# A change to a kernel

A Trainium2 kernel in raw Bass. Each change is traced through the code before it is run; then its result is given, and at the end why.

## The inputs

From the reference program:

~~~python
kernel_name = 'mk_macaron_d2_jaxref_r8_3252b5'
~~~

The reference program's inputs, by name, type and shape:

~~~text
L0_attn_x: float32 [16, 256, 128]
L0_attn_w_qkv: float32 [384, 128]
L0_attn_w_gated: float32 [128, 128]
L0_attn_w_proj: float32 [128, 128]
L0_attn_gn_weight: float32 [128]
L0_attn_gn_bias: float32 [128]
L0_ffn_rW1: float32 [128, 512]
L0_ffn_rb1: float32 [512]
L0_ffn_rW2: float32 [512, 512]
L0_ffn_rb2: float32 [512]
L0_ffn_rW3: float32 [512, 8]
L0_ffn_rb3: float32 [8]
L0_ffn_eW1: float32 [8, 128, 512]
L0_ffn_eb1: float32 [8, 512]
L0_ffn_eW2: float32 [8, 512, 128]
L0_ffn_eb2: float32 [8, 128]
L1_attn_w_qkv: float32 [384, 128]
L1_attn_w_proj: float32 [128, 128]
L1_attn_b_proj: float32 [128]
L1_ffn_wq: float32 [128, 128]
L1_ffn_wk: float32 [128, 128]
L1_ffn_wv: float32 [128, 128]
L1_ffn_wp: float32 [128, 128]
L1_ffn_wo: float32 [128, 128]
L1_ffn_ln1_g: float32 [128]
L1_ffn_ln1_b: float32 [128]
L1_ffn_ln2_g: float32 [128]
L1_ffn_ln2_b: float32 [128]
L1_ffn_sel_w: float32 [128, 32]
L1_ffn_keys: float32 [32, 128, 128]
L1_ffn_values: float32 [32, 128, 128]
~~~

## The kernel

This version passes the check below. Parts that the changes do not touch are left out, as marked.

~~~python
from contextlib import ExitStack
import numpy as np
import concourse.bass as bass
from concourse import mybir
F32 = mybir.dt.float32
F32R = mybir.dt.float32r
BF16 = mybir.dt.bfloat16
U32 = mybir.dt.uint32
ALU = mybir.AluOpType
ACT = mybir.ActivationFunctionType
AX = mybir.AxisListType
P = 128
B, T, C = 16, 256, 128
# ... lines 14 to 21 left out
ROWS = 96
# ... lines 23 to 34 left out
class Pool_:
# ... lines 36 to 46 left out
    def sem(self, name):
        self.sems.append(self.nc.alloc_semaphore(f"{self.tag}_{name}"))
        return self.sems[-1]
def steps(eng, first, last, step, lead=1, trail=1):
    s = first
    while s < first + lead or (last - trail - s + 1) % 2:
        step((s, s % 2))
        s += 1
    pairs = (last - trail - s + 1) // 2
    base = s
    with eng.Fori(0, pairs) as p:
        for q in (0, 1):
            step((p * 2 + (base + q), (base + q) % 2), inner=True)
    for s in range(base + 2 * pairs, last + 1):
        step((s, s % 2))
def is_first(s, at=0):
    return isinstance(s, int) and s == at
def within(s, first, last):
    return not isinstance(s, int) or first <= s <= last
def before(item, n=1):
    return (item[0] - n, (item[1] + n) % 2)
def after(item):
    return (item[0] + 1, (item[1] + 1) % 2)
def routed_ffn(nc, tag, x_sb, k, w):
    G, GT, NB = B // 2, 4, 2
    S = E0 * CAP
    SW, NW = 2 * CAP, E0 // 2
    W = GT * P
    x_g = x_sb[:, :, :].rearrange("p (g t) c -> p g t c", t=GT)
    with ExitStack() as ctx:
        a = Pool_(nc, ctx, tag)
        xn = a.sb("xn", [P, 2, GT, C])
        stats = a.sb("stats", [P, GT, 6])
        mv = a.sb("mv", [P, GT, 2])
        veps = a.sb("veps", [P, GT])
        rstd = a.sb("rstd", [P, GT])
        xt = a.sb("xt", [P, W])
        xt_hi, xt_lo = a.sb("xt_hi", [P, W], F32R), a.sb("xt_lo", [P, W], F32R)
        h1 = a.sb("h1", [P, KH, W])
        h1_hi, h1_lo = a.sb("h1_hi", [P, KH, W], F32R), a.sb("h1_lo", [P, KH, W], F32R)
        h2 = a.sb("h2", [P, KH, W])
        lg = a.sb("lg", [P, GT, E0])
        top = a.sb("top", [P, GT])
        ex = a.sb("ex", [P, GT, E0])
        den = a.sb("den", [P, GT])
        sc = a.sb("sc", [P, GT, E0])
        best = a.sb("best", [P, GT, 8])
        best_at = a.sb("best_at", [P, GT, 8], U32)
        best_f = a.sb("best_f", [P, GT, 2])
        eq = a.sb("eq", [P, GT, 2, E0])
        mask = a.sb("mask", [P, GT, E0], BF16)
        off = a.sb("off", [P, GT, E0])
        pos = a.sb("pos", [P, GT, E0])
        d = a.sb("d", [P, 2, GT * E0, CAP])
        g = a.sb("g", [P, 2, GT * E0, CAP])
        xd = a.sb("xd", [P, E0, NB, CAP])
        hh = w.shared[:, 0:E0 * KH * NB * CAP].rearrange("p (e j s) -> p e j s", e=E0, j=KH)
        eot = a.sb("eot", [P, NB, E0, CAP])
        eos = a.sb("eos", [ROWS, NB, NW, C])
        gts = a.sb("gts", [ROWS, GT, NW, P])
        ra = Ring(a.ps("ra", [P, 2, 512]), a.sem("ra_filled"), a.sem("ra_emptied"), 5, 2)
        rv = Ring(a.ps("rv", [P, 2, 512]), a.sem("rv_filled"), a.sem("rv_emptied"), 6, 2)
        ea = Ring(a.ps("ea", [P, 2, 512]), a.sem("ea_filled"), a.sem("ea_emptied"), 9, 2)
# ... lines 110 to 119 stand in the diff
            if w.load is not None:
                w.load(sp)
                w.load_positions(sp)
        ROUTE_H1 = ((ra, 1), (rv, 0), (ra, 2), (rv, 1))
        ROUTE_H2 = ((ra, 3), (rv, 2), (ra, 4), (rv, 3))
        @block.tensor
        def _(pe):
            def turn_x(it):
                pe.wait_ge(ra.emptied, ra.nth(it, 0))
                pe.wait_ge(xn_ready, it[0] * GT + GT)
                for t in range(GT):
                    mm = nc.tensor.transpose(ra.bank(it, 0)[:, t * P:(t + 1) * P], xn[:, it[1], t, :], k.ident)
                mm.then_inc(ra.filled, 1)
            def split_product(out, pairs):
                for j, ((w_hi, w_lo), (v_hi, v_lo)) in enumerate(pairs):
                    nc.tensor.matmul(out, w_hi, v_hi, start=(j == 0), stop=False)
                    nc.tensor.matmul(out, w_hi, v_lo, start=False, stop=False)
                    mm = nc.tensor.matmul(out, w_lo, v_hi, start=False, stop=(j == len(pairs) - 1))
                return mm
            def layer1(it, m):
                ring, n = ROUTE_H1[m]
                if m == 0:
                    pe.wait_ge(xt_ready, it[0] + 1)
                    if is_first(it[0]):
                        pe.wait_ge(w.router_lo_ready, 2)
                pe.wait_ge(ring.emptied, ring.nth(it, n))
                chunk = slice(m * P, (m + 1) * P)
                split_product(ring.bank(it, n), [((w.rw1_hi[:, chunk], w.rw1_lo[:, chunk]),
                                                  (xt_hi[:, :], xt_lo[:, :]))]).then_inc(ring.filled, 1)
            def layer2(it, m):
                ring, n = ROUTE_H2[m]
                if m == 0:
                    pe.wait_ge(h1_ready, it[0] * KH + KH)
                pe.wait_ge(ring.emptied, ring.nth(it, n))
                chunk = slice(m * P, (m + 1) * P)
                split_product(ring.bank(it, n), [((w.rw2_hi[:, j, chunk], w.rw2_lo[:, j, chunk]),
                                                  (h1_hi[:, j, :], h1_lo[:, j, :])) for j in range(KH)])\
                    .then_inc(ring.filled, 1)
            def logits(it, t):
                if t == 0:
                    pe.wait_ge(rv.emptied, rv.nth(it, 4))
                    pe.wait_ge(ra.emptied, ra.done(it, 4))
                    pe.wait_ge(rv.emptied, rv.done(it, 3))
                for j in range(KH):
                    mm = nc.tensor.matmul(rv.bank(it, 4)[:, t * E0:(t + 1) * E0],
                                          h2[:, j, t * P:(t + 1) * P], w.rw3[:, j, :],
                                          start=(j == 0), stop=(j == KH - 1))
                if t == GT - 1:
                    mm.then_inc(rv.filled, 1)
            def count(it):
                pe.wait_ge(rv.emptied, rv.nth(it, 5))
                pe.wait_ge(mask_step, it[0] + 1)
                for t in range(GT):
                    out = rv.bank(it, 5)[:, t * E0:(t + 1) * E0]
                    if t % TT:
                        nc.tensor.matmul(out, k.ones_bf, mask[:, t - 1, :], start=True, stop=False)
                    mm = nc.tensor.matmul(out, k.tri_bf, mask[:, t, :], start=(t % TT == 0), stop=True)
                mm.then_inc(rv.filled, 1)
            def slots(it):
                pe.wait_ge(d_ready, it[0] + 1)
                for b, ring in enumerate((ea, ev)):
# ... lines 181 to 210 left out
            def turn_slots(it):
                pe.wait_ge(ea.emptied, ea.done(it, 5))
                pe.wait_ge(ev.emptied, ev.done(it, 5))
                for b, ring in enumerate((ea, ev)):
# ... lines 215 to 219 left out
            def turn_weights(it):
                pe.wait_ge(g_ready, it[0] + 1)
# ... lines 222 to 237 left out
            def step(it, inner=False):
                r = it if within(it[0], 0, G - 1) else None
                e = before(it) if within(it[0], 1, G) else None
                if is_first(it[0]):
# ... lines 242 to 266 left out
                if within(it[0], 0, G - 2):
# ... lines 268 to 272 left out
                if is_first(it[0]):
                    pe.wait_ge(w.experts_loaded, w.experts_count)
            pe.wait_ge(k.loaded, k.loaded_count)
            steps(pe, 0, G, step, lead=1, trail=2)
        @block.scalar
        def _(act):
# ... lines 279 to 296 left out
                                                ACT.Relu, bias=w.eb1[:, e, j:j + 1])
                last.then_inc(ea.emptied, 1)
            def step(it, inner=False):
                r = it if within(it[0], 0, G - 1) else None
                e = before(it) if within(it[0], 1, G) else None
                if is_first(it[0]):
                    take_x(it)
                if r:
                    route_hidden(r, 0)
                    route_hidden(r, 1)
                if e:
                    act.wait_ge(ea.filled, ea.nth(e, 0))
                    nc.scalar.activation(xd[:, :, 0, :], ea.bank(e, 0)[:, 0:S].rearrange("p (e s) -> p e s", e=E0),
                                         ACT.Copy).then_inc(ea.emptied, 1)
                    hidden(e, 0)
                    hidden(e, 2)
                if r:
                    route_hidden(r, 2)
                if e:
                    hidden(e, 4)
                    hidden(e, 6)
                if r:
                    route_hidden(r, 3)
                if e:
                    act.wait_ge(ea.filled, ea.nth(e, 5))
                    for n in range(4):
                        last = nc.scalar.activation(eot[:, :, n, :], ea.bank(e, 5)[:, n * P:n * P + SW]
                                                    .rearrange("p (b s) -> p b s", b=NB), ACT.Identity,
                                                    bias=w.eb2[:, n:n + 1])
                    last.then_inc(ea.emptied, 1)
                if r and e:
                    softmax_exp(r)
                if within(it[0], 0, G - 2):
                    take_x(after(it))
                if e:
                    act.wait_ge(ea.filled, ea.nth(e, 6))
                    nc.scalar.activation(eos[0:SW, 0, :, :].rearrange("p v c -> p (v c)"), ea.bank(e, 6)[0:SW, :],
                                         ACT.Copy).then_inc(ea.emptied, 1)
                    for t in (0, 2):
                        act.wait_ge(ea.filled, ea.nth(e, 7 + t // 2))
                        nc.scalar.activation(gts[0:SW, t, :, :].rearrange("p v c -> p (v c)"),
                                             ea.bank(e, 7 + t // 2)[0:SW, :], ACT.Copy).then_inc(ea.emptied, 1)
                if r and not e:
                    softmax_exp(r)
                if is_first(it[0]):
                    act.wait_ge(padded, 2)
                    act.wait_ge(w.experts_loaded, w.experts_count)
            def softmax_exp(it):
                act.wait_ge(lg_ready, it[0] + 1)
                nc.scalar.activation(ex[:, :, :], lg[:, :, :], ACT.Exp).then_inc(ex_ready, 1)
            act.wait_ge(w.router_loaded, w.router_count)
            if w.load is not None:
                for hi, full in ((w.rw1_hi[:, :], w.rw1[:, :]), (w.rw2_hi[:, :, :], w.rw2[:, :, :])):
                    nc.scalar.activation(hi, full, ACT.Copy).then_inc(w.router_hi_ready, 1)
            steps(act, 0, G, step, lead=1, trail=2)
        @block.vector
        def _(dve):
            dve.sem_inc(rv.emptied, rv.banks)
# ... lines 355 to 360 stand in the diff
                nc.vector.memset(k.idle, 0.0)
                for t in range(GT):
                    last = nc.vector.bn_aggr(mv[:, t, :], stats[:, t, :])
                last.then_inc(ln_aggr, 1)
            def ln_apply(it):
                i = it[0]
                dve.wait_ge(ln_rstd, i + 1)
                for t in range(GT):
                    nc.vector.tensor_scalar(xn[:, it[1], t, :], x_g[:, i, t, :], mv[:, t, 0:1], rstd[:, t:t + 1],
                                            ALU.subtract, ALU.mult).then_inc(xn_ready, 1)
            def route_hidden(it, n):
                out, bias = ((h1, w.rb1), (h2, w.rb2))[n // 2]
                m = 1 + 2 * (n % 2)
                dve.wait_ge(rv.filled, rv.nth(it, n))
                if n < 2:
                    nc.vector.tensor_scalar(h1_hi[:, m, :], rv.bank(it, n), bias[:, m:m + 1], 0.0, ALU.add, ALU.max)
                nc.vector.tensor_scalar(out[:, m, :], rv.bank(it, n), bias[:, m:m + 1], 0.0,
                                        ALU.add, ALU.max).then_inc(rv.emptied, 1)
            def softmax_shift(it):
                i = it[0]
                dve.wait_ge(rv.filled, rv.nth(it, 4))
                nc.vector.tensor_tensor(lg[:, :, :], rv.bank(it, 4)[:, 0:GT * E0].rearrange("p (t e) -> p t e", t=GT),
                                        w.rb3[:, :].unsqueeze(1).to_broadcast([P, GT, E0]),
                                        ALU.add).then_inc(rv.emptied, 1)
                dve.wait_ge(rv.emptied, rv.done(it, 4))
                nc.vector.tensor_reduce(top[:, :], lg[:, :, :], AX.X, ALU.max).then_inc(top_ready, 1)
                dve.wait_ge(top_ready, i + 1)
                nc.vector.tensor_tensor(lg[:, :, :], lg[:, :, :], top[:, :].unsqueeze(2).to_broadcast([P, GT, E0]),
                                        ALU.subtract).then_inc(lg_ready, 1)
            def softmax_divide(it):
                i = it[0]
                dve.wait_ge(ex_ready, i + 1)
                nc.vector.tensor_reduce(den[:, :], ex[:, :, :], AX.X, ALU.add).then_inc(den_step, 1)
                dve.wait_ge(den_step, i * 2 + 1)
                nc.vector.reciprocal(den[:, :], den[:, :]).then_inc(den_step, 1)
                if not is_first(i):
                    dve.wait_ge(g_ready, i)
                dve.wait_ge(den_step, i * 2 + 2)
                nc.vector.tensor_tensor(sc[:, :, :], ex[:, :, :], den[:, :].unsqueeze(2).to_broadcast([P, GT, E0]),
                                        ALU.mult).then_inc(sc_ready, 1)
            def pick(it):
                i = it[0]
                dve.wait_ge(sc_ready, i + 1)
                nc.vector.memset(k.idle, 0.0)
                for t in range(GT):
                    last = nc.vector.max(best[:, t, :], sc[:, t, :])
                last.then_inc(best_step, 1)
                dve.wait_ge(best_step, i * 2 + 1)
                nc.vector.memset(k.idle, 0.0)
                for t in range(GT):
                    last = nc.vector.max_index(best_at[:, t, :], best[:, t, :], sc[:, t, :])
                last.then_inc(best_step, 1)
                dve.wait_ge(best_step, i * 2 + 2)
                nc.vector.tensor_copy(best_f[:, :, :], best_at[:, :, 0:2]).then_inc(bestf, 1)
            def mark(it):
                i = it[0]
                dve.wait_ge(bestf, i * 2 + 1)
                for n in range(2):
                    last = nc.vector.tensor_tensor(eq[:, :, n, :], k.iota8.unsqueeze(1).to_broadcast([P, GT, E0]),
                                                   best_f[:, :, n:n + 1].to_broadcast([P, GT, E0]), ALU.is_equal)
                last.then_inc(bestf, 1)
                dve.wait_ge(bestf, i * 2 + 2)
                nc.vector.tensor_tensor(mask[:, :, :], eq[:, :, 0, :], eq[:, :, 1, :], ALU.add).then_inc(mask_step, 1)
                dve.wait_ge(mask_step, i + 1)
                nc.vector.tensor_scalar(off[:, :, :], mask[:, :, :], -1000.0, 1000.0, ALU.mult, ALU.add)\
                    .then_inc(off_ready, 1)
            def place(it):
                i = it[0]
                dve.wait_ge(off_ready, i + 1)
# ... lines 430 to 433 left out
                nc.vector.tensor_tensor(d[:, it[1], :, :], k.iota40.unsqueeze(1).to_broadcast([P, GT * E0, CAP]),
                                        pos[:, :, :].rearrange("p t e -> p (t e)").unsqueeze(2)
                                        .to_broadcast([P, GT * E0, CAP]), ALU.is_equal).then_inc(d_ready, 1)
# ... lines 437 to 463 left out
            def step(it, inner=False):
                r = it if within(it[0], 0, G - 1) else None
                e = before(it) if within(it[0], 1, G) else None
                following = after(it) if within(it[0], 0, G - 2) else None
                if is_first(it[0]):
                    ln_measure(it)
                    ln_apply(it)
                    nc.vector.memset(eos[64:ROWS, :, :, :].rearrange("p b v c -> p (b v c)"), 0.0).then_inc(padded, 1)
                    nc.vector.memset(gts[64:ROWS, :, :, :].rearrange("p t v c -> p (t v c)"), 0.0).then_inc(padded, 1)
                    dve.wait_ge(w.router_loaded, w.router_count)
                    if w.load is not None:
                        for n, (lo, full, hi) in enumerate(((w.rw1_lo[:, :], w.rw1[:, :], w.rw1_hi[:, :]),
# ... lines 476 to 500 left out
                if e:
                    experts_last(e)
                if r:
                    softmax_shift(r)
                if e:
                    turned(e, 0)
                if r:
                    softmax_divide(r)
                if e:
                    turned(e, 1)
                if r:
                    pick(r)
                if e:
                    turned(e, 2)
                if r:
                    mark(r)
                if e:
                    residual(e)
                if is_first(it[0]):
                    dve.wait_ge(w.experts_loaded, w.experts_count)
                    if w.load is not None:
                        w.split_positions(dve)
            dve.wait_ge(k.loaded, k.loaded_count)
            steps(dve, 0, G, step, lead=1, trail=2)
        @block.gpsimd
        def _(pool):
            def ln_root(it):
                pool.wait_ge(ln_aggr, it[0] + 1)
                nc.gpsimd.tensor_tensor(veps[:, :], mv[:, :, 1], k.eps[:, 0:GT], ALU.add).then_inc(ln_veps, 1)
                pool.wait_ge(ln_veps, it[0] + 1)
                nc.gpsimd.tensor_tensor(rstd[:, :], veps[:, :], k.minus_half[:, 0:GT], ALU.pow).then_inc(ln_rstd, 1)
            def weigh(it):
                pool.wait_ge(d_ready, it[0] + 1)
                nc.gpsimd.tensor_tensor(g[:, it[1], :, :], d[:, it[1], :, :],
                                        sc[:, :, :].rearrange("p t e -> p (t e)").unsqueeze(2)
                                        .to_broadcast([P, GT * E0, CAP]), ALU.mult).then_inc(g_ready, 1)
            def rest_of_x(it):
                pool.wait_ge(ra.emptied, ra.done(it, 0))
                nc.gpsimd.tensor_tensor(xt_lo[:, :], xt[:, :], xt_hi[:, :], ALU.subtract).then_inc(xt_ready, 1)
            def rest_of_h1(it, m):
                ring, n = ROUTE_H1[m]
                pool.wait_ge(ring.emptied, ring.done(it, n))
                nc.gpsimd.tensor_tensor(h1_lo[:, m, :], h1[:, m, :], h1_hi[:, m, :], ALU.subtract)\
                    .then_inc(h1_ready, 1)
            def step(it, inner=False):
                s = it[0]
                if is_first(s):
                    ln_root(it)
                    rest_of_x(it)
                if within(s, 0, G - 1):
                    rest_of_h1(it, 0)
                if within(s, 1, G):
                    weigh(before(it))
                if within(s, 0, G - 1):
                    for m in range(1, KH):
                        rest_of_h1(it, m)
                if within(s, 0, G - 2):
                    ln_root(after(it))
# ... lines 559 to 564 stand in the diff
        self.fills = fills
    def _place(self, it, name):
        s, par = it
        present = [n for n, first in self.fills if within(s, first, first + B - 1)]
        if isinstance(s, int):
            n = sum(1 for u in range(s) for _, first in self.fills if within(u, first, first + B - 1))
            return n + present.index(name), n + present.index(name)
        all_, late = len(self.fills), sum(first for _, first in self.fills)
        at = present.index(name)
        return s * all_ - late + at, (par + 4) * all_ - late + at
    def nth(self, it, name):
        return self._place(it, name)[0] + 1
    def bank(self, it, name):
        return self.psum[:, self._place(it, name)[1] % self.banks, :]
    def done(self, it, name):
        return self.nth(it, name) + self.banks
class Pipeline:
    LAST = B + 2
    @staticmethod
    def start(it):
        return it if within(it[0], 0, B - 1) else None
    @staticmethod
    def prepare(it):
        return before(it) if within(it[0], 1, B) else None
    @staticmethod
    def attend(it):
        return before(it, 2) if within(it[0], 2, B + 1) else None
    @staticmethod
    def finish(it):
        return before(it, 3) if within(it[0], 3, B + 2) else None
    @staticmethod
    def run(eng, step):
        steps(eng, 0, Pipeline.LAST, step, lead=3, trail=3)
def heads_of(v):
    def at(vm, par, t):
        whole = vm[:, par, t, :, :]
        return bass.AP(whole.tensor, whole.offset, [list(whole.ap[0]), [C + HD, QUAD], [QUAD * HD, H // QUAD], [1, HD]])
    return at(*v)
STACKED = 16 * 2 * len(RUNS)
def slots_of(part, run, each, n):
    return bass.AP(part.tensor, part.offset, [[each, run], [H * n, HD], [1, H * n]])
USED = 6 * HD
BOUNCED, LANDED = 16 * 6, 16 * 2
def write_slots(sp, parts, scratch, bounced):
    slots = scratch.rearrange("u n c t -> u c n t")
    sp.dma_start(slots[0, :, 0:3, :], parts[:, 0, 0, :].unsqueeze(1).to_broadcast([P, 3, T])).then_inc(bounced, 16)
    sp.dma_start(slots[0, :, 3:5, :], parts[:, 1, 0, :].unsqueeze(1).to_broadcast([P, 2, T])).then_inc(bounced, 16)
    sp.dma_start(slots[0, :, 5:6, :], parts[:, 2:3, 0, :]).then_inc(bounced, 16)
    sp.dma_start(slots[1, :, 0:3, :], parts[:, 0:3, 1, :]).then_inc(bounced, 16)
    sp.dma_start(slots[1, :, 3:5, :], parts[:, 0:2, 1, :]).then_inc(bounced, 16)
    sp.dma_start(slots[1, :, 5:6, :], parts[:, 0:1, 1, :]).then_inc(bounced, 16)
class Bench:
    def __init__(self, psum, filled, emptied, order, banks=2):
        self.psum, self.filled, self.emptied, self.order, self.banks = psum, filled, emptied, order, banks
        self.place = {item: n for n, item in enumerate(order)}
        self.turn = {}
        for n, (name, i) in enumerate(order):
            self.turn[name, i] = 1 + sum(1 for other, _ in order[:n] if emptied[other] is emptied[name])
# ... lines 623 to 631 left out
def stack_parts(sp, parts, scratch, qs, ks, parts_ready, bounced, stacked, passed, sr):
    def step(it, inner=False):
        i, par = it
        if not is_first(i):
# ... lines 636 to 646 left out
        if not is_first(i) and not is_first(i, 1):
# ... lines 648 to 650 left out
        for u, dst in enumerate((qs, ks)):
# ... lines 652 to 655 left out
def retention(nc, tag, x_sb, k, io):
    x_b = x_sb[:, :, :].rearrange("p (b t) c -> p b t c", t=TT)
    NS, DB, AR, SB, VB = 16, 3, 3, 5, 4
    LAST = B + 3
    with ExitStack() as ctx:
# ... lines 661 to 670 left out
        qs, ks = k.qs, k.ks
# ... lines 672 to 686 left out
        desk_taken, desk_turned = a.sem("desk_taken"), a.sem("desk_turned")
        emptied = {name: desk_taken for name in ("xt", "o", "gm", "v", "gv", "g")}
        emptied.update(q=desk_turned, k=desk_turned)
        desk = Bench(a.ps("desk", [P, 2, 512]), a.sem("desk_filled"), emptied, order)
        (loaded, vm_zero, ln_stats, ln_aggr, ln_veps, ln_rstd, xn_ready, q_ready, k_ready, part0, rest0,
         part1, parts_ready, bounced, stacked, sd_filled, so_filled, masked, copied, av_done, y_stats, y_aggr, dm_ready,
         qv_ready, y_veps, y_rstd, ga_ready, nb_ready, yn_ready, gated_ready, x_done, gnw_ready) = [a.sem(n) for n in (
# ... lines 694 to 703 left out
        def _(sp):
# ... lines 705 to 708 left out
            for i in range(B):
# ... lines 710 to 717 left out
                for u, dst in enumerate((qs, ks)):
# ... lines 719 to 722 left out
        def _(pe):
            def scores(i, r, half):
# ... lines 725 to 729 left out
                block_ = slice(half * P, (half + 1) * P)
                for j in range(QUAD):
                    h = j * QUAD + r
                    mm = nc.tensor.matmul(sd[:, n % DB, j, :], ks[:, par, h, block_], qs[:, par, h, block_], start=True,
# ... lines 734 to 740 left out
                for j in range(QUAD):
                    h = j * QUAD + r
                    mm = nc.tensor.matmul(so[:, j, :], ks[:, par, h, 0:P], qs[:, par, h, P:T], start=True, stop=True)
                mm.then_inc(so_filled, 1)
            def values(i, r):
# ... lines 746 to 752 left out
                for j in range(QUAD):
                    q = slice(j * QUAD * HD, (j + 1) * QUAD * HD)
                    nc.tensor.matmul(y_ps[q, i % 2, 0:T], vm[:, i % VB, 0, r, q], att[:, n % AR, j, :],
                                     start=(r == 0), stop=False, skip_group_check=True)
                for j in range(QUAD):
                    q = slice(j * QUAD * HD, (j + 1) * QUAD * HD)
# ... lines 759 to 1057 left out
def positions_weights(nc, a, io, w):
    w.selw, w.ln = a.sb("selw", [P, E1]), a.sb("ln", [P, 4])
    w.ws = a.sb("ws", [ROWS, 2, H, C], BF16)
    w.small_loaded, w.small_count = a.sem("small_loaded"), 32
    w.wp_loaded, w.wp_split, w.wp_bounced, w.ws_stacked = [a.sem(n) for n in (
        "wp_loaded", "wp_split", "wp_bounced", "ws_stacked")]
    scratch = nc.dram_tensor("wp_scratch", (6, P, C), BF16, kind="Internal").ap()
    def load(sp):
        sp.dma_start(w.wp[:, :, :], io["wp"]).then_inc(w.wp_loaded, 16)
        sp.dma_start(w.selw[:, :], io["selw"]).then_inc(w.small_loaded, 16)
        sp.dma_start(w.ln[:, :], io["ln"]).then_inc(w.small_loaded, 16)
        sp.wait_ge(w.wp_split, 4)
        sp.dma_start(scratch.rearrange("n c f -> c n f"), w.wp_parts[:, :, :, :].rearrange("c n u f -> c (n u) f"))\
            .then_inc(w.wp_bounced, 16)
        sp.wait_ge(w.wp_bounced, 16)
        for first, run in RUNS:
            for u in range(2):
                sp.dma_start(w.ws[first * HD:(first + run) * HD, u, :, :].rearrange("s h f -> s (h f)"),
                             slots_of(scratch[u], run, 2 * P * C, C)).then_inc(w.ws_stacked, 16)
        sp.wait_ge(w.small_loaded, w.small_count)
        sp.wait_ge(w.ws_stacked, STACKED)
# ... lines 1079 to 1089 left out
    w.load_positions, w.split_positions = load, split
def relative_ffn(nc, tag, x_sb, k, w, io):
    with ExitStack() as ctx:
# ... lines 1093 to 1095 left out
        softmax_attention(nc, f"{tag}a", x_sb, k, io, w, x2t, gates)
        mixture(nc, f"{tag}m", x_sb, k, io, x2t, gates)
def plain_attention(nc, tag, x_sb, k, io):
    softmax_attention(nc, tag, x_sb, k, io)
def softmax_attention(nc, tag, x_sb, k, io, w=None, x2t_all=None, gates=None):
    rel = w is not None
    x_b = x_sb[:, :, :].rearrange("p (b t) c -> p b t c", t=TT)
    SB = 2 if rel else 4
# ... lines 1104 to 1106 left out
    with ExitStack() as ctx:
# ... lines 1108 to 1114 left out
        qs, ks = k.qs, k.ks
# ... lines 1116 to 1140 left out
        sr = Ring(a.ps("sr", [P, SB, 512]), a.sem("sr_filled"), a.sem("sr_emptied"), NR, SB)
        tr = [Ring(a.ps(f"tr{e}", [P, 1, 512]), a.sem(f"tr{e}_filled"), a.sem(f"tr{e}_emptied"), NR // 2, 1)
              for e in range(2)]
        y_ps = a.ps("y", [P, 512])
        desk = Desk(a.ps("desk", [P, 1, 512]), a.sem("desk_filled"), a.sem("desk_emptied"),
                    [("rz", 3), ("v", 1), ("o", 3)] + ([("x2t", 3), ("sel", 3)] if rel else []) +
                    [("xt", 0), ("qk", 0)], 1)
        if rel:
            ur = Ring(a.ps("ur", [P, 2, 512]), a.sem("ur_filled"), a.sem("ur_emptied"), H, 2)
        names = ("loaded wq_scaled vm_zero ln_stats ln_aggr ln_veps ln_rstd xn_ready part1 rest1 part2 parts_ready "
                 "bounced stacked passed nm_ready av_done rz_ready rz8_ready yn_ready bias_added x_done").split()
        (loaded, wq_scaled, vm_zero, ln_stats, ln_aggr, ln_veps, ln_rstd, xn_ready, part1, rest1, part2, parts_ready,
         bounced, stacked, passed, nm_ready, av_done, rz_ready, rz8_ready, yn_ready, bias_added, x_done) = [
             a.sem(n) for n in names]
        if rel:
            names = ("src_ready src_stats src_aggr src_veps src_rstd pe_split rr_ready rr_hi_ready rr_lo_ready s1_ready s1_stats s1_aggr s1_veps "
                     "s1_rstd x2_ready gate_step gates_ready").split()
            (src_ready, src_stats, src_aggr, src_veps, src_rstd, pe_split, rr_ready, rr_hi_ready, rr_lo_ready, s1_ready, s1_stats, s1_aggr,
             s1_veps, s1_rstd, x2_ready, gate_step, gates_ready) = [a.sem(n) for n in names]
# ... lines 1160 to 1165 left out
        def relating(it, n, ahead=AHEAD):
# ... lines 1167 to 1171 left out
        def later_than(b, first):
            return not isinstance(b[0], int) or b[0] >= first
        LOADS = 16 * (4 if rel else 3)
        @block.sync
        def _(sp):
# ... lines 1177 to 1183 left out
            stack_parts(sp, parts, scratch, qs, ks, parts_ready, bounced, stacked, passed, sr)
        @block.tensor
        def _(pe):
# ... lines 1187 to 1189 left out
            def relate(b, hs):
# ... lines 1191 to 1195 left out
                for u in range(2):
                    mm = nc.tensor.matmul(out[:, u * T:(u + 1) * T], w.ws[:, u, h, :], qs[:, b[1], h, :],
                                          start=True, stop=True)
                mm.then_inc(ur.filled, 1)
            def scores(b, n):
# ... lines 1201 to 1204 left out
                for x in range(2):
                    h = (2 * jj + x) * QUAD + r
                    out = sr.bank(b, n)[:, x * T:(x + 1) * T]
                    mm = nc.tensor.matmul(out, qs[:, b[1], h, t * P:(t + 1) * P], ks[:, b[1], h, :],
                                          start=True, stop=not rel)
                    if rel:
                        at = (slice(None), (n - t + x) % RRS, slice(t * P, (t + 1) * P))
# ... lines 1212 to 1225 left out
            def values(b, r):
# ... lines 1227 to 1230 left out
                for st in range(TT):
                    for j in range(QUAD):
                        q = slice(j * QUAD * HD, (j + 1) * QUAD * HD)
# ... lines 1234 to 1237 left out
            def small(it, n):
# ... lines 1239 to 1277 left out
                if n == 15 and b:
                    if is_first(b[0]):
# ... lines 1280 to 1285 left out
            def step(it, inner=False):
                if attend(it) and is_first(attend(it)[0]):
# ... lines 1288 to 1320 left out
        def _(act):
# ... lines 1322 to 1341 left out
            def small(it, n):
# ... lines 1343 to 1346 left out
                if n == VALUES - 3 and p:
                    bank = taken(it, "v")
                    if is_first(p[0]):
                        act.wait_ge(vm_zero, 1)
                    if not is_first(p[0]) and not is_first(p[0], 1):
# ... lines 1352 to 1356 left out
                if n == VALUES - 1 and e:
                    bank = taken(it, "o")
                    if not is_first(e[0]):
# ... lines 1360 to 1367 left out
                if rel and n == 12 and e:
                    bank = taken(it, "sel")
                    if not is_first(e[0]):
# ... lines 1371 to 1381 left out
                if n == 15 and b:
                    bank = taken(it, "qk")
                    if not is_first(b[0]):
# ... lines 1385 to 1407 left out
        def _(dve):
# ... lines 1409 to 1480 left out
            def small(it, n):
# ... lines 1482 to 1507 left out
                if p:
                    i, par = p
                    if n == 1:
                        if not is_first(i) and not is_first(i, 1):
# ... lines 1512 to 1517 left out
                if b:
# ... lines 1519 to 1529 left out
                    if n == 10:
                        dve.wait_ge(ln_rstd, i + 1)
                        normalise(lambda t: xn[:, t, :], (lambda t: src[:, i, t, :]) if rel else x_of, mv, rstd, xn_ready)
                        if is_first(i):
# ... lines 1534 to 1606 left out
def mixture(nc, tag, x_sb, k, io, x2t, gates):
    G, GT, HB, RB, GB, SB = 8, 4, 4, 3, 2, 4
    LAG, W = 3, GT * P
    CHUNK, LOADED = 8, 4
    N = G * E1
    with ExitStack() as ctx:
# ... lines 1613 to 1626 left out
        (weights_hi, weights_lo, x_hi_ready, x_lo_ready, gturn_done, gt_ready, gt_stored, hr_filled, ht_ready, hi_ready,
         lo_ready, out_done, yt_ready, turn_done, x_done) = [a.sem(n) for n in (
             "weights_hi weights_lo x_hi_ready x_lo_ready gturn_done gt_ready gt_stored hr_filled ht_ready hi_ready "
             "lo_ready out_done yt_ready turn_done x_done").split()]
        fetched = [a.sem(f"fetched{n}") for n in range(SB)]
        gate_in = [a.sem(f"gate_in{n}") for n in range(GB)]
        block = ctx.enter_context(nc.Block())
        x_g = x_sb[:, :, :].rearrange("p (g t) c -> p g (t c)", t=GT)
        x2_g = x2t[:, :, :].rearrange("p (g t) c -> p g (t c)", t=GT)
        CHUNKS = [(name, c) for c in range(0, E1, CHUNK) for name in ("keys", "values")]
        ORDER = {item: n for n, item in enumerate(CHUNKS)}
        @block.sync
        def _(sp):
# ... lines 1640 to 1658 left out
            for q in range(N // LOADED):
# ... lines 1660 to 1662 left out
                if q % (E1 // LOADED) == 5 and q // (E1 // LOADED) < G - 1:
# ... lines 1664 to 1669 left out
        def _(pe):
# ... lines 1671 to 1709 left out
            for n in range(N + LAG):
# ... lines 1711 to 1714 left out
                if n % E1 == 8 and n // E1 < G - 1:
# ... lines 1716 to 1718 left out
            turn_back(G - 1)
        @block.scalar
        def _(act):
# ... lines 1722 to 1743 left out
            for n in range(N):
# ... lines 1745 to 1751 left out
                if e == 12 and g < G - 1:
                    split_x(g + 1)
                if e == 10 and g < G - 1:
# ... lines 1755 to 1757 left out
            take_y(G - 1)
        @block.vector
        def _(dve):
            def rest_of_weights(n):
                name, c = CHUNKS[n]
                dve.wait_ge(weights_hi, n + 1)
                nc.vector.tensor_tensor(halves[name][1][:, c:c + CHUNK, :], full[:, n % SB, :, :],
                                        halves[name][0][:, c:c + CHUNK, :], ALU.subtract).then_inc(weights_lo, 1)
            def residual(g):
                dve.wait_ge(turn_done, g + 1)
                nc.vector.scalar_tensor_tensor(x_g[:, g, :], turned[:, :], 0.5, x_g[:, g, :], ALU.mult, ALU.add)\
                    .then_inc(x_done, 1)
            rest_of_weights(0)
            rest_of_weights(1)
            for n in range(N):
                g, e = n // E1, n % E1
                q = n // LOADED
                dve.wait_ge(hr_filled, n + 1)
                if n % LOADED == 0:
                    dve.wait_ge(gate_in[q % GB], 16 * (q // GB + 1))
                if n >= RB:
                    dve.wait_ge(lo_ready, n - RB + 1)
                nc.vector.scalar_tensor_tensor(ht[:, n % RB, :], hr[:, n % HB, :], 0.0, gate[:, q % GB, n % LOADED, :],
                                               ALU.max, ALU.mult).then_inc(ht_ready, 1)
                if n % 3 == 0 and n // 3 + 2 < len(CHUNKS):
                    rest_of_weights(n // 3 + 2)
                if e == LAG + 5 and g:
                    residual(g - 1)
            residual(G - 1)
        @block.gpsimd
        def _(pool):
            def rest_of_x(g):
                pool.wait_ge(x_hi_ready, g + 1)
                nc.gpsimd.tensor_tensor(x_lo[:, g % 2, :], x2_g[:, g, :], x_hi[:, g % 2, :], ALU.subtract).then_inc(x_lo_ready, 1)
            rest_of_x(0)
            for n in range(N):
                g, e = n // E1, n % E1
                pool.wait_ge(hi_ready, n + 1)
                if n >= RB:
                    pool.wait_ge(out_done, n - RB + 1)
                nc.gpsimd.tensor_tensor(ht_lo[:, n % RB, :], ht[:, n % RB, :], ht_hi[:, n % RB, :], ALU.subtract)\
                    .then_inc(lo_ready, 1)
                if e == 14 and g < G - 1:
                    rest_of_x(g + 1)
class Constants:
    pass
class Weights:
    pass
def constants(nc, a, cst):
    k = Constants()
    table = a.sb("table", [P, cst.shape[1]])
    bf = a.sb("bf", [P, 2 * P], BF16)
    half = a.sb("half", [P, 16])
    k.idle = a.sb("idle", [P, 1])[:, :]
    k.ident = table[:, 0:P]
    k.iota40 = table[:, 2 * P:2 * P + CAP]
    k.iota8 = table[:, 2 * P + CAP:2 * P + CAP + E0]
    k.iota32 = table[:, 2 * P + CAP + E0:2 * P + CAP + E0 + E1]
    k.tri_bf, k.ones_bf = bf[:, 0:P], bf[:, P:2 * P]
# ... lines 1817 to 1834 stand in the diff
            nc.vector.memset(k.eps, EPS).then_inc(k.loaded, 1)
            nc.vector.memset(k.minus_half, -0.5).then_inc(k.loaded, 1)
# ... lines 1837 to 1847 stand in the diff
    with ExitStack() as ctx:
        a = Pool_(nc, ctx, "store")
        stored = a.sem("stored")
        block = ctx.enter_context(nc.Block())
        @block.sync
        def _(sp):
            sp.dma_start(out.rearrange("b (t p) c -> p (b t) c", p=P), x_sb[:, :, :]).then_inc(stored, 16)
            sp.wait_ge(stored, 16)
def layer0_weights(nc, a, io, w):
    w.shared = a.sb("shared", [P, max(HID + KH * HID, E0 * KH * 2 * CAP)])
    w.rw1 = w.shared[:, 0:HID]
    w.rw2 = w.shared[:, HID:HID + KH * HID].rearrange("p (j h) -> p j h", j=KH)
    w.rw3 = a.sb("rw3", [P, KH, E0])
    w.rb1, w.rb2, w.rb3 = a.sb("rb1", [P, KH]), a.sb("rb2", [P, KH]), a.sb("rb3", [P, E0])
    w.ew1, w.ew2 = a.sb("ew1", [P, E0, HID]), a.sb("ew2", [P, E0, KH, C])
    w.eb1, w.eb2 = a.sb("eb1", [P, E0, KH]), a.sb("eb2", [P, E0])
    w.rw1_hi, w.rw1_lo = a.sb("rw1_hi", [P, HID], F32R), a.sb("rw1_lo", [P, HID], F32R)
    w.rw2_hi, w.rw2_lo = a.sb("rw2_hi", [P, KH, HID], F32R), a.sb("rw2_lo", [P, KH, HID], F32R)
    w.wp, w.wp_rest = a.sb("wp", [P, 2, C]), a.sb("wp_rest", [P, 2, C])
    w.wp_parts = a.sb("wp_parts", [P, 3, 2, C], BF16)
# ... lines 1868 to 1884 stand in the diff
        a = Pool_(nc, ctx, "all")
        x_sb = a.sb("x", [P, B * TT, C])
# ... lines 1887 to 1895 stand in the diff
            if 2 in stages:
                retention(nc, "r2", x_sb, k, io)
            if 3 in stages:
                routed_ffn(nc, "f3", x_sb, k, w)
        if 4 in stages:
            relative_ffn(nc, "f4", x_sb, k, w, io)
        if 5 in stages:
            plain_attention(nc, "a5", x_sb, k, io)
        if 6 in stages:
            relative_ffn(nc, "f6", x_sb, k, w, io)
        store_x(nc, x_sb, io["out"])
def shape_tables():
    i = np.arange(P)
    cst = np.concatenate([np.eye(P), (i[:, None] < i[None, :]).astype(float), np.tile(np.arange(CAP), (P, 1)),
                          np.tile(np.arange(E0), (P, 1)), np.tile(np.arange(E1), (P, 1))], 1)
    half = np.arange(0, HD, 2)
    freq = np.repeat(1.0 / 10000.0 ** (half / HD), 2)[None, :] * np.arange(T)[:, None]
    scale = np.repeat((half + 0.4 * HD) / (1.4 * HD), 2)[None, :] ** ((np.arange(T) - T // 2) / 512.0)[:, None]
    sign = np.tile([-1.0, 1.0], HD // 2)[None, :]
    rope = np.stack([np.cos(freq) * scale, np.sin(freq) * scale * sign, np.cos(freq) / scale,
                     np.sin(freq) / scale * sign])
    gamma = (1.0 - 2.0 ** (-5.0 - np.arange(H)))[None, :, None, None]
    power = (np.arange(T) - T // 2)[None, None, None, :]
    rope = np.repeat(rope.transpose(2, 0, 1), H, 0).reshape(HD, H, 4, T)
    rope = np.concatenate([rope[:, :, 0:2] * gamma ** power * HD ** -0.5, rope[:, :, 2:4] * gamma ** -power], 2).reshape(P, 4, T)
    causal = (i[:, None] <= i[None, :]).astype(float)
    group = np.kron(np.eye(H), np.full((HD, HD), 1.0 / HD))
    w = 1.0 / 10000.0 ** (np.arange(0, C, 2) / C)
    ang = w[:, None] * np.arange(T)[None, :]
    pe = np.concatenate([np.sin(ang), np.cos(ang)], 0)
    turn = np.stack([np.tile(np.cos(ang), (2, 1)), np.concatenate([np.sin(ang), -np.sin(ang)], 0)], 1)
    f = lambda v: np.ascontiguousarray(v, np.float32)
    return {"cst": f(cst), "rope": f(rope), "causal": f(causal), "group": f(group), "pe": f(pe), "turn": f(turn)}
def layouts(v):
    v = {n: np.asarray(a) for n, a in v.items()}
    swap = np.arange(C) ^ 1
    dh = np.arange(C).reshape(H, HD).T.reshape(-1)
    qkv0 = v["L0_attn_w_qkv"].reshape(3, C, C)
    qkv1 = v["L1_attn_w_qkv"].reshape(3, C, C)
    col = lambda a: a.reshape(-1, P).T
    out = {
        "x": v["L0_attn_x"],
        "rW1": v["L0_ffn_rW1"], "rb1": col(v["L0_ffn_rb1"]),
        "rW2": v["L0_ffn_rW2"].reshape(KH, P, HID).transpose(1, 0, 2), "rb2": col(v["L0_ffn_rb2"]),
        "rW3": v["L0_ffn_rW3"].reshape(KH, P, E0).transpose(1, 0, 2), "rb3": v["L0_ffn_rb3"],
        "eW1": v["L0_ffn_eW1"].transpose(1, 0, 2),
        "eb1": v["L0_ffn_eb1"].reshape(E0, KH, P).transpose(2, 0, 1),
        "eW2": v["L0_ffn_eW2"].reshape(E0, KH, P, C).transpose(2, 0, 1, 3), "eb2": v["L0_ffn_eb2"].T,
        "w0": np.concatenate([qkv0[0][dh].T, qkv0[0][swap][dh].T, qkv0[1][dh].T, qkv0[1][swap][dh].T, v["L0_attn_w_gated"].T,
                              qkv0[2].T], 1),
        "w0p": v["L0_attn_w_proj"].T, "gnw": col(v["L0_attn_gn_weight"]), "gnb": col(v["L0_attn_gn_bias"]),
        "w5": np.concatenate([qkv1[0][dh].T, qkv1[1][dh].T, qkv1[2].T], 1), "w5p": v["L1_attn_w_proj"].T,
        "b5p": v["L1_attn_b_proj"],
        "w4": np.concatenate([v["L1_ffn_wq"][:, dh], v["L1_ffn_wk"][:, dh], v["L1_ffn_wv"]], 1), "w4p": v["L1_ffn_wo"],
        "wp": np.stack([v["L1_ffn_wp"].T[dh], np.roll(v["L1_ffn_wp"], C // 2, 0).T[dh]], 1),
        "ln": np.stack([v["L1_ffn_ln1_g"], v["L1_ffn_ln1_b"], v["L1_ffn_ln2_g"], v["L1_ffn_ln2_b"]], 1),
        "selw": v["L1_ffn_sel_w"], "keys": v["L1_ffn_keys"].transpose(1, 0, 2),
        "values": v["L1_ffn_values"].transpose(1, 0, 2),
# ... lines 1954 to 1959 left out
    arrays, io = {}, {}
    for name, a in {**layouts(inputs), **shape_tables()}.items():
        arrays[f"in_{name}"] = np.ascontiguousarray(a)
        io[name] = nc.dram_tensor(f"in_{name}", a.shape, mybir.dt.from_np(a.dtype), kind="ExternalInput").ap()
# ... lines 1964 to 1966 left out
~~~

## The check

Each version is built for the chip and then run in the instruction-level simulator with its race detector on. The run must end, and the outputs must be finite and agree with the reference within bounds. A version can fail by a data race, a semaphore race, a deadlock, NaN or inf, wrong values, a read of memory that it has not written, or a refusal by the build. The simulator fills memory that was never written with NaN and refuses most reads of bytes that still belong to an earlier tile.

## Change 1, to the kernel above

~~~diff
--- before.py
+++ after.py
@@ -110,10 +110,10 @@
         ev = Ring(a.ps("ev", [P, 2, 512]), a.sem("ev_filled"), a.sem("ev_emptied"), 10, 2)
         ln_stats, ln_aggr, ln_veps, ln_rstd, xn_ready = [a.sem(n) for n in (
             "ln_stats", "ln_aggr", "ln_veps", "ln_rstd", "xn_ready")]
-        top_ready, lg_ready, ex_ready, den_step, sc_ready, best_step, bestf, mask_step, off_ready, d_ready, g_ready, padded, xt_ready, h1_ready = [
+        top_ready, lg_ready, ex_ready, den_step, sc_ready, best_step, bestf, mask_step, off_ready, d_ready, g_ready, padded, xt_ready, h1_ready, zeroed = [
             a.sem(n) for n in ("top_ready", "lg_ready", "ex_ready", "den_step", "sc_ready", "best_step", "bestf",
                                "mask_step", "off_ready", "d_ready", "g_ready", "padded",
-                               "xt_ready", "h1_ready")]
+                               "xt_ready", "h1_ready", "zeroed")]
         block = ctx.enter_context(nc.Block())
         @block.sync
         def _(sp):
@@ -355,6 +355,10 @@
             dve.sem_inc(ev.emptied, ev.banks)
             def ln_measure(it):
                 i = it[0]
+                if w.load is not None and is_first(i):
+                    dve.wait_ge(k.x_first, 16)
+                if w.load is not None and is_first(i, 1):
+                    dve.wait_ge(k.x_rest, 16)
                 for t in range(GT):
                     nc.vector.bn_stats(stats[:, t, :], x_g[:, i, t, :]).then_inc(ln_stats, 1)
                 dve.wait_ge(ln_stats, i * GT + GT)
@@ -559,6 +563,11 @@
                     rest_of_x(after(it))
             pool.wait_ge(k.loaded, k.loaded_count)
             steps(pool, 0, G, step, lead=1, trail=2)
+            if w.load is not None:
+                pool.wait_ge(g_ready, G)
+                for n, (tile, rows) in enumerate([(t, r) for t in (k.qs, k.ks) for r in (slice(32, 64), slice(64, ROWS))]):
+                    nc.gpsimd.memset(tile[rows, :, :, :].rearrange("p a h t -> p (a h t)"), 0.0).then_inc(zeroed, 1)
+                    pool.wait_ge(zeroed, n + 1)
 class Desk:
     def __init__(self, psum, filled, emptied, fills, banks):
         self.psum, self.filled, self.emptied, self.banks = psum, filled, emptied, banks
@@ -1817,18 +1826,21 @@
     k.eps, k.minus_half = half[:, 0:8], half[:, 8:16]
     k.table, k.bf, k.half, k.source = table, bf, half, cst
     k.loaded, k.loaded_count = a.sem("loaded"), 5
+    k.x_first, k.x_rest = a.sem("x_first"), a.sem("x_rest")
     k.qs, k.ks = a.sb("qs", [ROWS, 2, H, T], BF16), a.sb("ks", [ROWS, 2, H, T], BF16)
     return k
-def load_x(nc, k, x, x_sb, ws):
+def load_x(nc, k, x, x_sb, w):
     with ExitStack() as ctx:
         a = Pool_(nc, ctx, "load")
-        x_in, table_in, zeroed = a.sem("x_in"), a.sem("table_in"), a.sem("zeroed")
+        table_in, zeroed = a.sem("table_in"), a.sem("zeroed")
+        x_t, first = x.rearrange("b (t p) c -> p (b t) c", p=P), 4
         block = ctx.enter_context(nc.Block())
         @block.sync
         def _(sp):
             sp.dma_start(k.table[:, :], k.source).then_inc(table_in, 16)
-            sp.dma_start(x_sb[:, :, :], x.rearrange("b (t p) c -> p (b t) c", p=P)).then_inc(x_in, 16)
-            sp.wait_ge(x_in, 16)
+            sp.dma_start(x_sb[:, 0:first, :], x_t[:, 0:first, :]).then_inc(k.x_first, 16)
+            w.load_router(sp)
+            sp.dma_start(x_sb[:, first:, :], x_t[:, first:, :]).then_inc(k.x_rest, 16)
         @block.vector
         def _(dve):
             nc.vector.memset(k.ones_bf, 1.0).then_inc(k.loaded, 1)
@@ -1837,11 +1849,9 @@
             dve.wait_ge(table_in, 16)
             nc.vector.tensor_copy(k.tri_bf, k.table[:, P:2 * P]).then_inc(k.loaded, 1)
             dve.sem_inc(k.loaded, 1)
-            for tile, rows in ((k.qs, slice(32, 64)), (k.qs, slice(64, ROWS)), (k.ks, slice(32, 64))):
-                nc.vector.memset(tile[rows, :, :, :].rearrange("p a h t -> p (a h t)"), 0.0)
         @block.gpsimd
         def _(pool):
-            for n, (tile, rows) in enumerate(((ws, slice(32, 64)), (ws, slice(64, ROWS)), (k.ks, slice(64, ROWS)))):
+            for n, (tile, rows) in enumerate(((w.ws, slice(32, 64)), (w.ws, slice(64, ROWS)))):
                 nc.gpsimd.memset(tile[rows, :, :, :].rearrange("p a h t -> p (a h t)"), 0.0).then_inc(zeroed, 1)
                 pool.wait_ge(zeroed, n + 1)
 def store_x(nc, x_sb, out):
@@ -1868,17 +1878,18 @@
     w.router_hi_ready, w.router_lo_ready = a.sem("router_hi_ready"), a.sem("router_lo_ready")
     w.router_loaded, w.router_count = a.sem("router_loaded"), 16 * 6
     w.experts_loaded, w.experts_count = a.sem("experts_loaded"), 16 * 4
-    def load(sp):
+    def load_router(sp):
         for dst, src in ((w.rw1, io["rW1"]), (w.rb1[:, :], io["rb1"]), (w.rw2, io["rW2"]),
                          (w.rb2[:, :], io["rb2"]), (w.rw3[:, :, :], io["rW3"]),
                          (w.rb3[:, :], io["rb3"].partition_broadcast(P))):
             sp.dma_start(dst, src).then_inc(w.router_loaded, 16)
+    def load(sp):
         for dst, src in ((w.ew1[:, :, :], io["eW1"]), (w.eb1[:, :, :], io["eb1"]), (w.eb2[:, :], io["eb2"]),
                          (w.ew2[:, :, :, :], io["eW2"])):
             sp.dma_start(dst, src).then_inc(w.experts_loaded, 16)
         sp.wait_ge(w.router_loaded, w.router_count)
         sp.wait_ge(w.experts_loaded, w.experts_count)
-    w.load = load
+    w.load, w.load_router = load, load_router
     return w
 def program(nc, io, stages=(1, 2, 3, 4, 5, 6)):
     with ExitStack() as ctx:
@@ -1887,9 +1898,9 @@
         k = constants(nc, a, io["cst"])
         w = Weights()
         positions_weights(nc, a, io, w)
-        load_x(nc, k, io["x"], x_sb, w.ws)
         with ExitStack() as layer:
             layer0_weights(nc, Pool_(nc, layer, "l0"), io, w)
+            load_x(nc, k, io["x"], x_sb, w)
             if 1 in stages:
                 routed_ffn(nc, "f1", x_sb, k, w)
                 w.load = None
~~~

### Trace

**Step 1. The diff, hunk by hunk.**
- Hunk 1 adds a semaphore `zeroed` to `routed_ffn`. The targets and the names each gain one entry, last in both lists.
- Hunk 2 adds two DVE waits at the top of `ln_measure`: `k.x_first` ≥ 16 for group 0 and `k.x_rest` ≥ 16 for group 1, while `w.load` is set.
- Hunk 3 adds four GpSimd memsets after `steps` on rows 32..64 and 64..96 of `k.qs` and `k.ks`, each with an increment and a wait on `zeroed`.
- Hunk 4 adds semaphores `x_first` and `x_rest` to the constants. `load_x` now takes `w`; it splits the x load at tile 4, issues the router load between the parts, and drops `x_in` with its wait.
- Hunk 5 removes three DVE memsets (qs 32..64, qs 64..96, ks 32..64) and one GpSimd memset (ks 64..96) from `load_x`; `ws` keeps its two.
- Hunk 6 splits `load` into `load_router` (six DMAs) and `load` (four expert DMAs plus both waits).
- Hunk 7 moves the call of `load_x` after `layer0_weights`.

**Step 2. Names and build order.** Does `load_x` meet a `w` that lacks something? It uses `w.ws`, set in `positions_weights`, and `w.load_router`, set on the line `w.load, w.load_router = load, load_router`. Both calls now precede `load_x`. The semaphores come from `a.sem`, so `load_zeroed` and `f1_zeroed` differ by tag. `load_x` allocates only semaphores, so moving it past `layer0_weights` shifts no SBUF tile. Three names more at a peak of a few dozen per stage stay well under the 256 of a NeuronCore.

**Step 3. The split of x.** With `GT = 4`, group 0 of `x_g` is tiles 0..3, which is `x_sb[:, 0:4, :]`. Groups 1..7 are tiles 4..31, which is `x_sb[:, 4:, :]`. The boundary falls between groups. Both sides of each DMA have matching shapes, [128, 4, 128] and [128, 28, 128], with 512-byte runs. The destinations are disjoint and each DMA has its own semaphore, so 16 means that DMA alone. As the Trainium skill's DMA page says, only the full 16 means that all data landed; both waits ask for 16.

**Step 4. The wait removed from `load_x`.** `sp.wait_ge(x_in, 16)` used to hold x back from everything after the block. Which reads are now uncovered? The printed readers of `x_g` are `bn_stats` in `ln_measure` and `tensor_scalar` in `ln_apply`, both on DVE. For group 0 the order is `ln_measure(it)` then `ln_apply(it)`, so `x_first` is passed first.

For group 1, `steps(dve, 0, G, step, lead=1, trail=2)` with G = 8 runs s = 0 as a Python integer. At s = 1, (8 − 2 − 1 + 1) = 6 is even, so the lead loop stops; three pairs cover s = 1..6, and then 7 and 8 run as integers. `following = after(it)` at s = 0 is (1, 1), an integer, so `is_first(i, 1)` is true there and the wait is emitted. In the loop body the first item is an expression, both tests are false, and groups 2..7 rely on the earlier wait on the same engine. That wait covers all of tiles 4..31.

The calls for `following` lie in left-out lines; the printed `ln_root(after(it))` for the same range on GpSimd needs a measure per step. ACT and GpSimd touch `xn`, `mv` and transposed banks in the printed code, not x. `residual(e)` first runs for e = 0 at s = 1, on DVE, after both waits.

**Step 5. Can the wait for x_rest hang?** SP issues table, x first, router and x rest with no wait between them. Nothing that they need comes from DVE. `table_in` still gets its 16, and DVE waits for it before `tri_bf`. The `k.loaded` increments are `ones_bf`, `eps`, `minus_half`, `tri_bf` and the explicit one: five, equal to `loaded_count`.

**Step 6. Router weights in flight past the block.** Six DMAs give 96, equal to `16 * 6`. They are now issued once, since `load` no longer contains them. ACT waits for `w.router_loaded` before it copies `rw1` and `rw2`; DVE waits before the low parts. `rw3` on PE is reached through `ra.done(it, 4)` and `rv.done(it, 3)`, whose drains follow those waits. The destinations live in the layer's pool, which outlives both blocks. Could `hh`, which shares `w.shared`, be written before the load lands? `hidden` starts at s = 1, after ACT passed the full count and made its high parts. For DVE's reads of the full weights, PE's `w.router_lo_ready` wait of 2 precedes layer 1 and hence the expert products. Unordered access does not appear.

**Step 7. The experts.** SP in f1 issues four DMAs (64) and then waits for 96 and 64. Both counts are reachable. `load_positions` then waits for `wp_split`, which DVE feeds after its own expert wait in step 0; the order is as it was.

**Step 8. The moved memsets.** Does every removed region reappear? The new list is qs 32..64, qs 64..96, ks 32..64 and ks 64..96: exactly the four removed. BF16 in SBUF is legal for GpSimd, and the pattern is the one kept for `ws`. `pool.wait_ge(g_ready, G)` needs 8; `weigh(before(it))` runs for s = 1..8, eight times on the same engine, so it is met. The waits on `zeroed` want 1, 2, 3, 4 with one increment each.

Does anything read qs or ks before these end? The printed users are `retention` and `softmax_attention`, which run in later blocks; f1's own work uses neither. GpSimd waits for the fourth memset's completion before leaving, which is stronger than the removed DVE memsets had. f3 runs with `w.load` None, so the zeros are not written again over live rows.

**Step 9. Neighbours.** DVE's `load_x` section now ends with `tri_bf` and its increment, and both are awaited by count. The `ws` memsets are awaited by GpSimd before f1's SP writes `ws`. A GpSimd memset beside DVE's last `residual` writes `k.qs` or `k.ks`, which `residual` does not touch.

**Step 10. Weighing.** No fault follows from the printed lines. The riskiest new access is `bn_stats` on tiles 4..7 while the second x DMA may still fly; `dve.wait_ge(k.x_rest, 16)`, emitted at s = 0 because `after(it)` is the integer 1, closes it. What remains is left-out code that might touch x on another engine. The forecast is that the version passes.

Verdict before the run: it passes the check (chance of passing: 90 in 100).

### Result

The version passed the check. It also gave the right result on a Trainium2 chip.

## Why change 1 passed

A near version failed with a data race:

~~~text
RaceCondition: Serialization hazard (Pool instruction with Q7 core 2 writing SBUF partitions 32-47 then Pool instruction with Q7 core 0 writing SBUF partitions 32-47): the earlier instruction is Pool instruction #71 and engine Pool is only synchronized with Pool instructions through #70 when the current instruction issues; two Q7 cores both reading, or both writing, the same 16 SBUF partitions at the same time can corrupt data and hang the Pool engine (seen on trn2 hardware). Make the Pool engine wait for the earlier instruction's completion before it issues the current one.
Earlier instruction:
[cut]
~~~

From that version to this one:

~~~diff
--- before.py
+++ after.py
@@ -565,4 +565,5 @@
             steps(pool, 0, G, step, lead=1, trail=2)
             if w.load is not None:
+                pool.wait_ge(g_ready, G)
                 for n, (tile, rows) in enumerate([(t, r) for t in (k.qs, k.ks) for r in (slice(32, 64), slice(64, ROWS))]):
                     nc.gpsimd.memset(tile[rows, :, :, :].rearrange("p a h t -> p (a h t)"), 0.0).then_inc(zeroed, 1)
~~~

The easiest break was at the end of the Pool stream. Step 8 of `steps(pool, 0, G, step, lead=1, trail=2)` runs only `weigh(before(it))`. That full-width `tensor_tensor` starts at partition 0, so its core 2 writes partitions 32-47 of `g`. The first new memset covers `slice(32, 64)` of `k.qs`; its cores count from partition 32, so core 0 writes partitions 32-47. The tiles differ, yet two cores work on the same 16 partitions.

`pool.wait_ge(g_ready, G)` keeps this right. `weigh` runs for s = 1 to 8, each raising `g_ready` by 1 on completion, so the value 8 means that the last `weigh` has finished. The `zeroed` waits cover each later memset in turn.

The near version lacks only that wait, and its message reports core 2 then core 0 on partitions 32-47, with Pool synchronized only through #70. The message cuts off before the instructions; #71 is likely the last `weigh`, the later one the `k.qs` memset.

The deciding rule, two cores on the same 16 partitions, comes from the message. The Trainium skill's GPSIMD page adds that consecutive Pool instructions are no barrier between cores. Before the change, these memsets sat in `load_x`: three on DVE and one, `k.ks` rows 64 to 96, on Pool, which ran only memsets there, each followed by a `zeroed` wait.

The trace in hindsight. The forecast was right. No step's conclusion is found false, but a detail of step 4 is: in the printed code `xn` is written by DVE and read by PE, and neither ACT nor GpSimd touches it. Step 8 came nearest to the deciding line, but it tested `pool.wait_ge(g_ready, G)` for reachability: "eight times on the same engine, so it is met". Why the wait is needed, with the last `weigh` and the first memset on the same partitions from different cores, was not asked. Step 10 named the `x_rest` read as the riskiest access instead.

Step 4 on the call for `following`, step 7 on `wp_split` and step 8 on f1 not using qs and ks rest partly on left-out lines. The pass settles those doubts for this version: the check found no race there, and the chip result was right.

To carry over. When Pool memsets on a partition slice are placed after full-width Pool work, check that Pool waits for the last of that work to complete, even when the tiles differ, because cores are counted from each operand's start partition.
